# A change to a kernel

A Trainium2 kernel in raw Bass. Each change is traced through the code before it is run; then its result is given, and at the end why.

## The inputs

From the reference program:

~~~python
kernel_name = 'mk_decoder_postln_d1_seqx_r4_6172a6'
~~~

The reference program's inputs, by name, type and shape:

~~~text
x: float32 [1, 2048, 256]
ctx_1024: float32 [1, 1601, 256]
L0_attn_u: float32 [256, 16]
L0_attn_v: float32 [256, 16]
L0_attn_decay_logit: float32 [16]
L0_attn_alpha_logit: float32 [16]
L0_attn_k_base_gate_logit: float32 []
L0_attn_k_base_kernel: float32 [4]
L0_attn_proj_w: float32 [256, 256]
L0_attn_proj_b: float32 [256]
L0_attn_norm1_w: float32 [256]
L0_attn_norm2_w: float32 [256]
L0_attn_mlp_w1: float32 [256, 1024]
L0_attn_mlp_b1: float32 [1024]
L0_attn_mlp_w2: float32 [1024, 256]
L0_attn_mlp_b2: float32 [256]
L0_xattn_Wq: float32 [256, 256]
L0_xattn_Wk: float32 [256, 256]
L0_xattn_Wv: float32 [256, 256]
L0_xattn_gru_wi: float32 [768, 256]
L0_xattn_gru_wh: float32 [768, 256]
L0_xattn_gru_bi: float32 [768]
L0_xattn_gru_bh: float32 [768]
L0_xattn_slot_norm_w: float32 [256]
L0_xattn_input_norm_w: float32 [256]
L0_ffn_router_w: float32 [256, 8]
L0_ffn_router_b: float32 [8]
L0_ffn_expert_bias: float32 [8]
L0_ffn_w1: float32 [8, 256, 1024]
L0_ffn_b1: float32 [8, 1024]
L0_ffn_w2: float32 [8, 1024, 256]
L0_ffn_b2: float32 [8, 256]
~~~

## The kernel

This version passes the check below. Parts that the changes do not touch are left out, as marked.

~~~python
from contextlib import ExitStack
import concourse.bass as bass
from concourse import mybir
F32 = mybir.dt.float32
F32R = mybir.dt.float32r
I32 = mybir.dt.int32
ALU = mybir.AluOpType
ACT = mybir.ActivationFunctionType
AX_X = mybir.AxisListType.X
P = 128
T = 2048
D = 256
DH = D // P
NT = T // P
CH = 512
NC = T // CH
TPC = CH // P
# ... lines 18 to 22 left out
FT = F // P
M = 1601
MT = -(-M // P)
MROWS = [min(P, M - m * P) for m in range(MT)]
ITERS = 3
NE = 8
# ... lines 29 to 31 left out
NEWTON = 3
RSQRT_STEPS = 2 + 3 * NEWTON
def bc(ap, axis, n):
    return ap.unsqueeze(axis).broadcast_to([*ap.shape[:axis], n, *ap.shape[axis:]])
class Chain:
    def __init__(self, eng, sem, base=0):
        self.eng, self.sem, self.n, self.base = eng, sem, 0, base
    def step(self, ins):
        self.n += 1
        ins.then_inc(self.sem, 1)
        self.eng.wait_ge(self.sem, self.base + self.n)
    def mark(self, ins):
        self.n += 1
        ins.then_inc(self.sem, 1)
        return self.base + self.n
# ... lines 47 to 50 left out
        chain.step(v.scalar_tensor_tensor(out=tmp, in0=y, scalar=-0.5, in1=y, op0=ALU.mult, op1=ALU.mult))
        chain.step(v.tensor_tensor(tmp, tmp, x, ALU.mult))
        chain.step(v.scalar_tensor_tensor(out=y, in0=tmp, scalar=1.5, in1=y, op0=ALU.add, op1=ALU.mult))
def three_pass(pe, out, w_hi, w_lo, x_hi, x_lo, start, stop):
    pe.matmul(out, w_hi, x_lo, start=start, stop=False)
    pe.matmul(out, w_lo, x_hi, start=False, stop=False)
    return pe.matmul(out, w_hi, x_hi, start=False, stop=stop)
def decay_attention_and_mlp(nc, io, shared):
    ident, ones, sT = shared["ident"], shared["ones"], shared["sT"]
    with ExitStack() as ctx:
        def sb(name, shape, dt=F32):
            return ctx.enter_context(nc.sbuf_tensor(name, shape, dt))
        def sem(name):
            return ctx.enter_context(nc.semaphore(name))
        bank = [ctx.enter_context(nc.psum_tensor(f"a_bank{i}", [P, CH], F32)) for i in range(8)]
# ... lines 66 to 104 left out
        S = sb("a_S", [P, 4, D])
# ... lines 106 to 115 left out
        vchain, achain, gchain = sem("a_vchain"), sem("a_achain"), sem("a_gchain")
        squares, zeroed, gammas, expos, coef_ok = (sem(f"a_{n}") for n in ("squares", "zeroed", "gammas", "expos", "coef_ok"))
# ... lines 118 to 126 left out
        def chunk(c):
            return slice(c * CH, (c + 1) * CH)
# ... lines 129 to 193 left out
        def _(act):
# ... lines 195 to 238 left out
            def high_part(c):
                for h in range(DH):
                    act.wait_ge(hT_mm, DH * c + h + 1)
                    act.activation(hT_hi[:, h, chunk(c % 3)], bank[2 + (c % 2) * 2 + h][:], ACT.Copy,
                                   scale=cols[:, 2 + h:3 + h]).then_inc(hT_hi_ok, 1)
# ... lines 244 to 251 left out
            for c in range(NC):
                for f in range(FT):
# ... lines 254 to 257 left out
                    act.activation(g32[:, f % 2], bank[6 + f % 2][:], ACT.Gelu_apprx_tanh,
                                   bias=cols[:, 4 + f:5 + f]).then_inc(gelu_ok, 1)
# ... lines 260 to 272 left out
        def _(v):
# ... lines 274 to 303 left out
            for g in range(2):
# ... lines 305 to 307 left out
                sq = qk_sq[:, ts].rearrange("p t a r -> p (t a) r")
# ... lines 309 to 391 left out
        def _(pe):
# ... lines 393 to 402 left out
            for t in range(NT + 2):
                if t == 0:
                    pe.wait_ge(cats, 2)
                if t < NT:
# ... lines 407 to 409 left out
                    pe.transpose(bank[t % 2][0:96, P:2 * P], kcat[:, t].rearrange("p s r -> p (s r)"),
                                 ident[:]).then_inc(turned, 1)
# ... lines 412 to 472 left out
            for c in range(NC):
# ... lines 474 to 489 left out
                for j in range(TPC):
# ... lines 491 to 493 left out
                    for f in range(FT):
                        pe.wait_ge(g_ok, c * FT + f + 1)
                        last = three_pass(pe, bank[t % 2][:, 0:D], g_hi[:, f, j * P:(j + 1) * P], g_lo[:, f, j * P:(j + 1) * P],
                                          w2_hi[:, f], w2_lo[:, f], f == 0, f == FT - 1)
                    last.then_inc(y_mm, 1)
            turn_x1(NC - 2)
            turn_x1(NC - 1)
def cross_attention(nc, io, shared):
# ... lines 502 to 508 stand in the diff
        def sem(name, stack=ctx):
            return stack.enter_context(nc.semaphore("x_" + name))
        psum = ctx.enter_context(nc.psum_tensor("x_psum", [P, 8, CH], F32))
        bank = [psum[:, i] for i in range(8)]
        w1 = shared["w1"] = nc.alloc_sbuf_tensor_at("w1", [P, NE, DH, F], F32, offset=-(-nc.sbuf_base // 32) * 32)
        kq_hi = sb("x_kq_hi", [P, DH, M], F32R)
        kq_lo = sb("x_kq_lo", [P, DH, M], F32R)
        v_hi = sb("x_v_hi", [P, MT, D], F32R)
        v_lo = sb("x_v_lo", [P, MT, D], F32R)
        E_beside = NE * DH * F // HALF - -(-2 * (DH * M + MT * D) // HALF)
        E_first = sb("x_E_first", [P, E_beside, HALF])
        sb("x_gap", [P, NE * DH * F - 2 * (DH * M + MT * D) - E_beside * HALF])
# ... lines 521 to 523 left out
        wh_lo = sb("x_wh_lo", [P, DH, G], F32R)
        rs16 = sb("x_rs16", [P, MT])
        bias = sb("x_bias", [P, 4 * DH])
        def hs(h):
            return slice(h * P, (h + 1) * P)
        def chunk(c):
# ... lines 530 to 546 stand in the diff
                if self.reused(c):
                    act.wait_ge(stat_mm, g - 1)
                act.activation(self.sq[c % 2], sT[:, :, chunk(c)], ACT.Square).then_inc(sq_ok, 1)
            def add_squares(self, pool, g, c):
                sq = self.sq[c % 2]
                pool.wait_ge(sq_ok, g + 1)
                pool.tensor_tensor(sq[:, 0], sq[:, 0], sq[:, 1], ALU.add).then_inc(sum_ok, 1)
            def square_sums(self, pe, g, c):
                pe.wait_ge(sum_ok, g + 1)
                if self.reused(c):
                    pe.wait_ge(diag_ok, g - 1)
                for j in range(TPC):
                    last = pe.matmul(bank[4 + c % 2][:, j:j + 1], self.sq[c % 2][:, 0, j * P:(j + 1) * P], ones[:, 0:1],
                                     start=True, stop=True)
                last.then_inc(stat_mm, 1)
            def rms(self, v, k, g, c):
                tiles = slice(c * TPC, (c + 1) * TPC)
                v.wait_ge(stat_mm, g + 1)
                k.step(v.tensor_scalar(st[:, 0, tiles], bank[4 + c % 2][:, 0:TPC], 1.0 / D, EPS_RMS, ALU.mult, ALU.add))
# ... lines 566 to 596 stand in the diff
        e = sb("x_e", [P, 2, HALF])
        p_hi = sb("x_p_hi", [P, 2, HALF], F32R)
        p_lo = sb("x_p_lo", [P, 2, HALF], F32R)
        acc = sb("x_acc", [P, T])
        rw = sb("x_rw", [P, NT])
        mx = sb("x_mx", [P, 2, NC + 2])
        inv = sb("x_inv", [P, MT, 3])
# ... lines 604 to 618 stand in the diff
        Q = 2 * MT
        def turn(q):
# ... lines 621 to 630 stand in the diff
                    src = e[0:n, m % 2] if half == 0 else E[m][0:n]
# ... lines 632 to 639 stand in the diff
                def updates_hi(c):
                    act.wait_ge(u_ok, it * NC + c + 1)
                    if c >= 2:
# ... lines 643 to 677 stand in the diff
                take_updates(3)
                updates_hi(0)
                for c in range(NC):
                    after = (it + 1) * NC + c - 1
                    if c + 1 < NC:
                        updates_hi(c + 1)
                    if c >= 1:
                        act.wait_ge(s_ok, it * GH + DH * c + 1)
                        norm.squares(act, after, c - 1)
                    for h in range(DH):
                        i = c * DH + h
                        r, z, arg, new = (gates[i % 2][:, j] for j in range(4))
                        act.wait_ge(r_mm, it * GH + i + 1)
# ... lines 691 to 715 stand in the diff
                    src = e[0:n, m % 2] if half == 0 else E[m][0:n]
                    v.wait_ge(p_hi_ok, it * Q + q + 1)
                    if q >= 2:
                        v.wait_ge(upd_mm, it * Q + q - 1)
# ... lines 720 to 775 stand in the diff
                    v.wait_ge(u_hi_ok, it * NC + c + 1)
                    v.tensor_tensor(u_lo[c % 2], U[c], u_hi[c % 2].bitcast(F32), ALU.subtract).then_inc(u_lo_ok, 1)
                updates_lo(0)
                norm_updates(2)
                norm_updates(3)
                for c in range(NC):
                    after = (it + 1) * NC + c - 1
                    if c + 1 < NC:
                        updates_lo(c + 1)
                    for h in range(DH):
                        i = c * DH + h
                        r, z, arg, new = (gates[i % 2][:, j] for j in range(4))
                        s = sT[:, h, chunk(c)]
                        v.wait_ge(hn_mm, it * GH + i + 1)
                        v.wait_ge(r_ok, it * GH + i + 1)
# ... lines 791 to 797 stand in the diff
                        v.wait_ge(in_mm, it * GH + i + 1)
                        v.tensor_tensor(arg, arg, bank[3], ALU.add).then_inc(arg_ok, 1)
                        v.wait_ge(n_ok, it * GH + i + 1)
# ... lines 801 to 825 stand in the diff
                    pe.wait_ge(p_lo_ok, it * Q + q + 1)
                    for c in range(2):
                        for h in range(DH):
                            b = (4 if half == 0 else 0) + DH * c + h
# ... lines 830 to 869 stand in the diff
                    updates = [(wi_hi, wi_lo, u_hi[c % 2][:, k], u_lo[c % 2][:, k], k) for k in range(DH)]
                    steps = slots * ("s" in parts) + updates * ("u" in parts)
                    for i, (w_hi, w_lo, x_hi, x_lo, k) in enumerate(steps):
                        if x_hi is updates[0][2]:
                            pe.wait_ge(u_lo_ok, it * NC + c + 1)
                        last = three_pass(pe, bank[b], w_hi[:, k, cols], w_lo[:, k, cols], x_hi, x_lo,
                                          i == 0, i == len(steps) - 1)
# ... lines 877 to 887 stand in the diff
                        if i > 0:
                            pe.wait_ge(r_ok, it * GH + i)
# ... lines 890 to 896 stand in the diff
                            norm.square_sums(pe, after, c - 1)
# ... lines 898 to 906 stand in the diff
    G = 3 * D
    def sb(name, shape, dt=F32):
        return ctx.enter_context(nc.sbuf_tensor("y_" + name, shape, dt))
    def sem(name):
        return ctx.enter_context(nc.semaphore("y_" + name))
# ... lines 912 to 918 left out
    cols = sb("cols", [P, 2 * DH])
    bi = sb("bi", [P, 2 * 3 * DH])
    junk = sb("junk", [P, 2, D])
# ... lines 922 to 928 stand in the diff
    wkq_mm, wkq_ok, kq_mm, kq_hi_ok, kq_lo_ok = (sem(n) for n in ("wkq_mm", "wkq_ok", "kq_mm", "kq_hi_ok", "kq_lo_ok"))
    wi_mm, wi_hi_ok, wi_lo_ok, wh_hi_ok, wh_lo_ok = sem("wi_mm"), sem("wi_hi_ok"), sem("wi_lo_ok"), sem("wh_hi_ok"), sem("wh_lo_ok")
    FULL = MT - 1
    keys = [(h, c) for c in range(-(-M // CH)) for h in range(DH)]
    gru = [(h, n0, min(CH, G - n0)) for h in range(DH) for n0 in range(0, G, CH)]
    with nc.Block() as block:
        @block.sync
        def _(sp):
# ... lines 937 to 942 left out
            sp.dma_start(cx[0:MROWS[-1], FULL], io["ctx"][FULL * P:]).then_inc(ld_c, 16)
# ... lines 944 to 947 left out
        def _(pool):
            for c in range(FIRST):
                norm.add_squares(pool, c, c)
            pool.wait_ge(wh_hi_ok, 1)
            pool.tensor_tensor(wh_lo[:], whT[:], wh_hi[:].bitcast(F32), ALU.subtract).then_inc(wh_lo_ok, 1)
            pool.wait_ge(v_hi_ok, 2)
            pool.tensor_tensor(v_lo[:, VG[1]], v32[:, VG[1]], v_hi[:, VG[1]].bitcast(F32), ALU.subtract).then_inc(wh_lo_ok, 1)
            pool.wait_ge(wh_lo_ok, 2)
        @block.scalar
# ... lines 957 to 964 stand in the diff
                act.wait_ge(kq_mm, i + 1)
# ... lines 966 to 980 stand in the diff
            act.wait_ge(ld_g, 48)
            act.activation(wh_hi[:], whT[:], ACT.Copy).then_inc(wh_hi_ok, 1)
            act.wait_ge(v32_ok, MT)
            for g in range(2):
                act.activation(v_hi[:, VG[g]], v32[:, VG[g]], ACT.Copy).then_inc(v_hi_ok, 1)
            for i, (h, n0, n) in enumerate(gru):
                act.wait_ge(wi_mm, i + 1)
                act.activation(wi_hi[:, h, n0:n0 + n], bank[4 + i][:, 0:n], ACT.Copy,
                               scale=cols[:, h:h + 1]).then_inc(wi_hi_ok, 1)
        @block.vector
        def _(v):
            k = Chain(v, vchain)
            v.memset(cx[:, FULL], 0.0).then_inc(zeroed, 1)
            v.memset(st[:], 0.0).then_inc(s_ok, 1)
            v.wait_ge(s_ok, 1)
            norm.rms(v, k, 0, 0)
            norm.rms(v, k, 1, 1)
# ... lines 998 to 1001 left out
            def keys_lo(i):
                h, c = keys[i]
                n = min(CH, M - c * CH)
                v.wait_ge(kq_hi_ok, i + 1)
                v.scalar_tensor_tensor(out=kq_lo[:, h, c * CH:c * CH + n], in0=bank[KEY_BANKS[i % DEEP]][:, 0:n],
# ... lines 1007 to 1022 stand in the diff
            rsqrt_steps(v, k, rs[:], ss[:], tmp[:])
            for m in range(MT):
                v.tensor_scalar(v32[:, m], cx[:, m], rs[:, m:m + 1], None, ALU.mult).then_inc(v32_ok, 1)
            k.step(v.tensor_scalar(rs16[:], rs[:], float(D) ** -0.5, None, ALU.mult))
# ... lines 1027 to 1029 left out
            k.mark(v.tensor_tensor(v_lo[:, VG[0]], v32[:, VG[0]], v_hi[:, VG[0]].bitcast(F32), ALU.subtract))
            for i, (h, n0, n) in enumerate(gru):
                v.wait_ge(wi_hi_ok, i + 1)
                v.scalar_tensor_tensor(out=wi_lo[:, h, n0:n0 + n], in0=bank[4 + i][:, 0:n], scalar=cols[:, h:h + 1],
                                       in1=wi_hi[:, h, n0:n0 + n].bitcast(F32), op0=ALU.mult,
                                       op1=ALU.subtract).then_inc(wi_lo_ok, 1)
            k.mark(v.tensor_tensor(bias[:, 0:2 * DH], bi[:, 0:2 * DH], bi[:, 3 * DH:5 * DH], ALU.add))
            k.mark(v.tensor_copy(bias[:, 2 * DH:3 * DH], bi[:, 2 * DH:3 * DH]))
            k.step(v.tensor_copy(bias[:, 3 * DH:], bi[:, 5 * DH:]))
            dest["steps"] = k.n
        @block.tensor
        def _(pe):
            norm.square_sums(pe, 0, 0)
            norm.square_sums(pe, 1, 1)
# ... lines 1044 to 1048 left out
            norm.broadcast(pe, 0, 0)
            norm.square_sums(pe, 2, 2)
            pe.wait_ge(wkq_ok, DH)
            pe.wait_ge(ld_cT, 16)
            for i, (h, c) in enumerate(keys):
                if i == 1 or i == 3:
                    norm.broadcast(pe, (i + 1) // 2, (i + 1) // 2)
                n = min(CH, M - c * CH)
                if i >= DEEP:
                    pe.wait_ge(kq_lo_ok, i - DEEP + 1)
                for k in range(DH):
                    last = pe.matmul(bank[KEY_BANKS[i % DEEP]][:, 0:n], wkq[:, k, h * P:(h + 1) * P], cxT[:, k, c * CH:c * CH + n],
# ... lines 1061 to 1067 stand in the diff
                                     start=(k == 0), stop=(k == DH - 1))
                last.then_inc(wi_mm, 1)
SLOTS = 256
SH = SLOTS // P
TOP = 2
TILES = T * TOP // SLOTS + NE - 1
ROWS = TILES * SLOTS
PLACES = ROWS // P
assert PLACES <= P
SHIFT = SLOTS.bit_length() - 1
def layer_norm_factors(v, k, tiles, z, stats, mv, rs, tmp, nb, counted):
    sl = slice(tiles[0], tiles[-1] + 1)
    for t in tiles:
        mark = k.mark(v.bn_stats(stats[:, t], z[:, t]))
    v.wait_ge(k.sem, mark)
    for t in tiles:
        mark = k.mark(v.bn_aggr(mv[:, t], stats[:, t]))
    v.wait_ge(k.sem, mark)
    k.step(v.tensor_scalar(nb[:, sl], mv[:, sl, 1], EPS_LN, None, ALU.add))
    rsqrt_steps(v, k, rs[:, sl], nb[:, sl], tmp[:, sl])
    v.scalar_tensor_tensor(out=nb[:, sl], in0=mv[:, sl, 0], scalar=-1.0, in1=rs[:, sl], op0=ALU.mult,
                           op1=ALU.mult).then_inc(counted, 1)
def route(nc, io, shared):
    ident, ones, sT = shared["ident"], shared["ones"], shared["sT"]
    emap, token_of, row_of, gate = shared["emap"], shared["token_of"], shared["row_of"], shared["gate"]
    w2, b1, b2, ld_e = (shared[n] for n in ("w2", "b1", "b2", "ld_e"))
# ... lines 1094 to 1096 left out
    with ExitStack() as ctx:
        def sb(name, shape, dt=F32):
            return ctx.enter_context(nc.sbuf_tensor("r_" + name, shape, dt))
        def sem(name):
            return ctx.enter_context(nc.semaphore("r_" + name))
        bank = [ctx.enter_context(nc.psum_tensor(f"r_bank{i}", [P, CH], F32)) for i in range(8)]
# ... lines 1103 to 1107 left out
        rw = sb("rw", [P, DH, NE])
# ... lines 1109 to 1141 left out
        ld_r, consts, gchain, vchain = (sem(n) for n in ("ld_r", "consts", "gchain", "vchain"))
        turn_mm, z_ok, norm_ok, x2_ok, x2T_mm, x2T_ok, lg_mm, sub_ok, exp_ok = (
            sem(n) for n in ("turn_mm", "z_ok", "norm_ok", "x2_ok", "x2T_mm", "x2T_ok", "lg_mm", "sub_ok", "exp_ok"))
# ... lines 1145 to 1148 left out
        def _(sp):
# ... lines 1150 to 1153 left out
            sp.dma_start(rw[:], io["router_w"].rearrange("(c p) e -> p c e", p=P)).then_inc(ld_r, 16)
# ... lines 1155 to 1164 left out
        def _(pool):
# ... lines 1166 to 1172 left out
            pool.iota(row_i[:], pattern=[[T, TOP], [P, NT]], base=1, channel_multiplier=1).then_inc(consts, 1)
# ... lines 1174 to 1181 left out
            for q in range(4):
                ks = quarter(q)
# ... lines 1184 to 1204 left out
        def _(v):
            k = Chain(v, vchain)
            for c in range(NC):
                tiles = list(range(c * TPC, (c + 1) * TPC))
# ... lines 1209 to 1269 left out
            for g in range(4):
                ks = quarter(g)
# ... lines 1272 to 1327 left out
def experts(nc, io, shared):
    ident, sT, emap = shared["ident"], shared["sT"], shared["emap"]
    token_of, row_of = shared["token_of"], shared["row_of"]
    w1, w2, b1, b2, ld_e = (shared[n] for n in ("w1", "w2", "b1", "b2", "ld_e"))
    FP = FT // 2
    with ExitStack() as ctx:
        def sb(name, shape, dt=F32):
            return ctx.enter_context(nc.sbuf_tensor("e_" + name, shape, dt))
        def sem(name):
            return ctx.enter_context(nc.semaphore("e_" + name))
        bank = [ctx.enter_context(nc.psum_tensor(f"e_bank{i}", [P, CH], F32)) for i in range(8)]
# ... lines 1339 to 1342 left out
        room = sT[:].rearrange("p c (a n) -> p (c a) n", n=CH)
# ... lines 1344 to 1410 left out
        def _(act):
# ... lines 1412 to 1418 left out
            def body(i, slot, n, first=False, last=False):
# ... lines 1420 to 1425 left out
                for f in range(FP):
# ... lines 1427 to 1429 left out
                    for a in range(2):
                        act.activation(g32[f % 2][:, a], bank[1 + f % 2][:, a * SLOTS:(a + 1) * SLOTS], ACT.Gelu,
                                       bias=b1[:, bass.ds(ex * FT + (2 * f + a), 1)]).then_inc(g32_ok, 1)
# ... lines 1433 to 1539 left out
def combine(nc, io, shared):
    gate, x2, yk, ld_back = shared["gate"], shared["rows_back"], shared["results_back"], shared["ld_back"]
    with ExitStack() as ctx:
        def sb(name, shape, dt=F32):
            return ctx.enter_context(nc.sbuf_tensor("c_" + name, shape, dt))
        def sem(name):
            return ctx.enter_context(nc.semaphore("c_" + name))
        stats, mv = sb("stats", [P, NT, 6]), sb("mv", [P, NT, 2])
        nb, rs, tmp = sb("nb", [P, NT]), sb("rs", [P, NT]), sb("tmp", [P, NT])
        vchain, gated, summed, norm_ok, out_ok, stored = (sem(n) for n in ("vchain", "gated", "summed", "norm_ok", "out_ok", "stored"))
        loaded, BEFORE = shared["loaded"], 16
        block = ctx.enter_context(nc.Block())
        def chunk(c):
            return slice(c * TPC, (c + 1) * TPC)
# ... lines 1554 to 1596 left out
def program(nc, io):
    with ExitStack() as ctx:
        def sb(name, shape, dt=F32):
            return ctx.enter_context(nc.sbuf_tensor(name, shape, dt))
        shared = {"ident": sb("ident", [P, P]), "ones": sb("ones", [P, P]), "sT": sb("sT", [P, DH, T])}
        shared["loaded"] = [ctx.enter_context(nc.semaphore(f"loaded{c}")) for c in range(NC)]
        decay_attention_and_mlp(nc, io, shared)
        shared |= {"ld_e": ctx.enter_context(nc.semaphore("ld_e"))}
# ... lines 1605 to 1650 left out
~~~

## The check

Each version is built for the chip and then run in the instruction-level simulator with its race detector on. The run must end, and the outputs must be finite and agree with the reference within bounds. A version can fail by a data race, a semaphore race, a deadlock, NaN or inf, wrong values, a read of memory that it has not written, or a refusal by the build. The simulator fills memory that was never written with NaN and refuses most reads of bytes that still belong to an earlier tile.

## Change 1, to the kernel above

~~~diff
--- before.py
+++ after.py
@@ -502,7 +502,7 @@
     ident, ones, sT = shared["ident"], shared["ones"], shared["sT"]
     HALF = T // 2
     G = 3 * D
-    V_STEPS, v_steps = NC * (1 + RSQRT_STEPS) + MT * (NC + 2) + 2 + NC * DH * 2, []
+    V_STEPS, v_steps = NC * (1 + RSQRT_STEPS) + MT + 2 + NC * DH * 2, []
     with ExitStack() as ctx:
         def sb(name, shape, dt=F32, stack=ctx):
             return stack.enter_context(nc.sbuf_tensor(name, shape, dt))
@@ -530,17 +530,23 @@
             return slice(c * CH, (c + 1) * CH)
         sn_hi = sb("x_sn_hi", [P, DH, T], F32R)
         sn_lo = sb("x_sn_lo", [P, DH, T], F32R)
-        diag = sb("x_diag", [P, 2, CH])
+        rsB = sb("x_rsB", [P, T])
         st = sb("x_st", [P, 3, NT])
-        (sq_ok, sum_ok, stat_mm, diag_ok, bc_mm, prod_ok, sn_hi_ok, sn_lo_ok, s_ok, vchain) = (
-            sem(n) for n in ("sq_ok", "sum_ok", "stat_mm", "diag_ok", "bc_mm", "prod_ok", "sn_hi_ok", "sn_lo_ok", "s_ok", "vchain"))
-        def factors(v, values, slot, counted, tiles):
+        (sq_ok, sum_ok, stat_mm, diag_ok, bc_mm, rsB_ok, s_hi_ok, s_lo_ok, s_ok, vchain) = (
+            sem(n) for n in ("sq_ok", "sum_ok", "stat_mm", "diag_ok", "bc_mm", "rsB_ok", "s_hi_ok", "s_lo_ok", "s_ok", "vchain"))
+        def factors(v, diag, values, slot, counted, tiles):
             for j, t in enumerate(tiles):
-                last = v.tensor_scalar(diag[:, slot, j * P:(j + 1) * P], ident[:], values[:, t:t + 1], None, ALU.mult)
+                last = v.tensor_scalar(diag[slot][:, j * P:(j + 1) * P], ident[:], values[:, t:t + 1], None, ALU.mult)
             last.then_inc(counted, 1)
+        def slots_hi(act, c):
+            act.activation(sn_hi[:, :, chunk(c)], sT[:, :, chunk(c)], ACT.Copy).then_inc(s_hi_ok, 1)
+        def slots_lo(v, g, c):
+            v.wait_ge(s_hi_ok, g + 1)
+            v.tensor_tensor(sn_lo[:, :, chunk(c)], sT[:, :, chunk(c)], sn_hi[:, :, chunk(c)].bitcast(F32),
+                            ALU.subtract).then_inc(s_lo_ok, 1)
         class SlotNorm:
-            def __init__(self, sq, u32, first=False):
-                self.sq, self.u32, self.first = sq, u32, first
+            def __init__(self, sq, diag, first=False):
+                self.sq, self.diag, self.first = sq, diag, first
             def reused(self, c):
                 return not (self.first and c < 2)
             def squares(self, act, g, c):
@@ -566,31 +572,22 @@
                 rsqrt_steps(v, k, st[:, 1, tiles], st[:, 0, tiles], st[:, 2, tiles])
                 if self.reused(c):
                     v.wait_ge(bc_mm, g - 1)
-                factors(v, st[:, 1], c % 2, diag_ok, range(c * TPC, (c + 1) * TPC))
+                factors(v, self.diag, st[:, 1], c % 2, diag_ok, range(c * TPC, (c + 1) * TPC))
             def broadcast(self, pe, g, c):
                 pe.wait_ge(diag_ok, g + 1)
                 if self.reused(c):
-                    pe.wait_ge(prod_ok, g - 1)
-                pe.matmul(bank[6 + c % 2], ones[:], diag[:, c % 2], start=True, stop=True).then_inc(bc_mm, 1)
-            def normed(self, v, g, c):
-                v.wait_ge(bc_mm, g + 1)
-                if self.reused(c):
-                    v.wait_ge(sn_hi_ok, g - 1)
-                    v.wait_ge(sn_lo_ok, g - 1)
-                v.tensor_tensor(self.u32[c % 2], sT[:, :, chunk(c)], bc(bank[6 + c % 2], 1, DH), ALU.mult).then_inc(prod_ok, 1)
-            def normed_hi(self, act, g, c):
-                act.wait_ge(prod_ok, g + 1)
-                act.activation(sn_hi[:, :, chunk(c)], self.u32[c % 2], ACT.Copy).then_inc(sn_hi_ok, 1)
-            def normed_lo(self, v, g, c):
-                v.wait_ge(sn_hi_ok, g + 1)
-                v.tensor_tensor(sn_lo[:, :, chunk(c)], self.u32[c % 2], sn_hi[:, :, chunk(c)].bitcast(F32),
-                                ALU.subtract).then_inc(sn_lo_ok, 1)
+                    pe.wait_ge(rsB_ok, g - 1)
+                pe.matmul(bank[6 + c % 2], ones[:], self.diag[c % 2], start=True, stop=True).then_inc(bc_mm, 1)
+            def keep(self, act, g, c):
+                act.wait_ge(bc_mm, g + 1)
+                act.activation(rsB[:, chunk(c)], bank[6 + c % 2], ACT.Copy).then_inc(rsB_ok, 1)
         with ExitStack() as pre:
             first_sq = sb("y_sq", [P, 2, DH, CH], stack=pre)
-            first_u32 = sb("y_u32", [P, 2, DH, CH], stack=pre)
-            first = SlotNorm([first_sq[:, i] for i in range(2)], [first_u32[:, i] for i in range(2)], first=True)
+            first_diag = sb("y_diag", [P, 2, CH], stack=pre)
+            first = SlotNorm([first_sq[:, i] for i in range(2)], [first_diag[:, i] for i in range(2)], first=True)
             dest = dict(kq_hi=kq_hi, kq_lo=kq_lo, v_hi=v_hi, v_lo=v_lo, wi_hi=wi_hi, wi_lo=wi_lo, wh_hi=wh_hi,
-                        wh_lo=wh_lo, rs16=rs16, bias=bias, norm=first, st=st, s_ok=s_ok, prod_ok=prod_ok, vchain=vchain)
+                        wh_lo=wh_lo, rs16=rs16, bias=bias, norm=first, st=st, s_ok=s_ok, rsB_ok=rsB_ok, vchain=vchain,
+                        slots_hi=slots_hi, slots_lo=slots_lo)
             prepare_context(nc, io, pre, bank, dest)
         E_rest = sb("x_E_rest", [P, MT - E_beside, HALF])
         E = [E_first[:, m] for m in range(E_beside)] + [E_rest[:, m] for m in range(MT - E_beside)]
@@ -604,15 +601,16 @@
         room = E_rest[:].rearrange("p m (a n) -> p (m a) n", n=CH)
         gates = [room[:, 4 + 4 * i:8 + 4 * i] for i in range(2)]
         sq = [room[:, 12 + DH * i:12 + DH * (i + 1)] for i in range(2)]
-        u32 = [room[:, 16 + DH * i:16 + DH * (i + 1)] for i in range(2)]
+        norm_diag = [room[:, 18 + i] for i in range(2)]
+        row_diag = [E_first[:, 0, chunk(i)] for i in range(2)]
         U = [e[:, c].rearrange("p (h n) -> p h n", h=DH) for c in range(2)] + [room[:, DH * c:DH * (c + 1)] for c in range(2)]
         u_hi = [p_hi[:, i].rearrange("p (h n) -> p h n", h=DH) for i in range(2)]
         u_lo = [p_lo[:, i].rearrange("p (h n) -> p h n", h=DH) for i in range(2)]
-        norm = SlotNorm(sq, u32)
-        (score_mm, neg_ok, exp_ok, inv_ok, p_hi_ok, p_lo_ok, acc_ok, upd_mm) = (
-            sem(n) for n in ("score_mm", "neg_ok", "exp_ok", "inv_ok", "p_hi_ok", "p_lo_ok", "acc_ok", "upd_mm"))
-        (U_ok, s_hi_ok, s_lo_ok, row_mm, rdiag_ok, rbc_mm, u_ok, u_hi_ok, u_lo_ok) = (
-            sem(n) for n in ("U_ok", "s_hi_ok", "s_lo_ok", "row_mm", "rdiag_ok", "rbc_mm", "u_ok", "u_hi_ok", "u_lo_ok"))
+        norm = SlotNorm(sq, norm_diag)
+        (score_mm, scaled, neg_ok, exp_ok, inv_ok, p_hi_ok, p_lo_ok, acc_ok, upd_mm) = (
+            sem(n) for n in ("score_mm", "scaled", "neg_ok", "exp_ok", "inv_ok", "p_hi_ok", "p_lo_ok", "acc_ok", "upd_mm"))
+        (U_ok, row_mm, rdiag_ok, rbc_mm, u_ok, u_hi_ok, u_lo_ok) = (
+            sem(n) for n in ("U_ok", "row_mm", "rdiag_ok", "rbc_mm", "u_ok", "u_hi_ok", "u_lo_ok"))
         (r_mm, z_mm, hn_mm, in_mm, r_ok, z_ok, hr_ok, arg_ok, n_ok) = (
             sem(n) for n in ("r_mm", "z_mm", "hn_mm", "in_mm", "r_ok", "z_ok", "hr_ok", "arg_ok", "n_ok"))
         GH = NC * DH
@@ -621,10 +619,17 @@
             if q < MT - 1:
                 return 0, q
             return {MT - 1: (1, 0), MT: (0, MT - 1)}.get(q, (1, q - MT))
+        LAST = NC - 1
+        opening = [(0, 0), (0, 1), (0, 2), (1, 0), (1, 1), (1, 2), (0, 3), (2, 0), (2, 1), (1, 3), (2, 2), (2, 3)]
+        multiplied = opening + [(m, c) for m in range(3, MT) for c in range(NC)]
+        taken = [(0, 0), (0, 1), (0, 2), (1, 0), (1, 1), (1, 2), (0, 3), (1, 3)] + [(m, c) for m in range(2, MT) for c in range(NC)]
+        score_no = {mc: i + 1 for i, mc in enumerate(multiplied)}
+        scaled_no = {mc: i + 1 for i, mc in enumerate(taken)}
+        SCORES = MT * NC
         block = ctx.enter_context(nc.Block())
         @block.scalar
         def _(act):
-            with act.Fori(0, ITERS) as it:
+            for it in range(ITERS):
                 def weights_hi(q):
                     half, m = turn(q)
                     n = MROWS[m]
@@ -632,8 +637,6 @@
                     if q >= 2:
                         act.wait_ge(upd_mm, it * Q + q - 1)
                     act.activation(p_hi[0:n, q % 2], src, ACT.Copy, scale=inv[0:n, m, 2:3]).then_inc(p_hi_ok, 1)
-                def slots_hi(c):
-                    act.activation(sn_hi[:, :, chunk(c)], sT[:, :, chunk(c)], ACT.Copy).then_inc(s_hi_ok, 1)
                 def take_updates(c):
                     b = 4 + DH * c if c < 2 else DH * (c - 2)
                     act.activation(U[c], psum[:, b:b + DH], ACT.Copy).then_inc(U_ok, 1)
@@ -643,35 +646,28 @@
                         act.wait_ge(in_mm, it * GH + DH * (c - 1))
                     act.activation(u_hi[c % 2], U[c], ACT.Copy).then_inc(u_hi_ok, 1)
                 act.wait_ge(s_ok, it * GH + 1)
-                norm.squares(act, it * NC + NC - 1, NC - 1)
-                norm.normed_hi(act, it * NC + NC - 1, NC - 1)
+                norm.squares(act, it * NC + LAST, LAST)
+                slots_hi(act, LAST)
+                norm.keep(act, it * NC + LAST, LAST)
                 for m in range(MT):
                     n = MROWS[m]
+                    act.wait_ge(neg_ok, it * MT + m + 1)
+                    for half in range(2):
+                        scores = e[0:n, m % 2] if half == 0 else E[m][0:n]
+                        act.activation(scores, scores, ACT.Exp, bias=inv[0:n, m, 0:1],
+                                       accum_out=mx[0:n, m % 2, NC + half:NC + half + 1]).then_inc(exp_ok, 1)
                     if m == MT - 1:
                         weights_hi(MT - 1)
-                    act.wait_ge(neg_ok, it * MT + m + 1)
-                    if m == 0:
-                        act.wait_ge(sn_lo_ok, it * NC + NC)
-                    for half in range(2):
-                        if half == 0 and m >= 2:
-                            act.wait_ge(acc_ok, it * MT * NC + (m - 2) * NC + 2)
-                            act.wait_ge(p_lo_ok, it * Q + m - 1)
-                        out = e[0:n, m % 2] if half == 0 else E[m][0:n]
-                        act.activation(out, psum[0:n, 2 * half:2 * half + 2].rearrange("p a n -> p (a n)"), ACT.Exp,
-                                       bias=inv[0:n, m, 0:1], scale=rs16[0:n, m:m + 1],
-                                       accum_out=mx[0:n, m % 2, NC + half:NC + half + 1]).then_inc(exp_ok, 1)
                     act.wait_ge(inv_ok, it * MT + m + 1)
                     weights_hi(m if m < MT - 1 else MT)
                 for m in range(1, MT):
                     weights_hi(MT + m)
                     if m == 2:
                         act.wait_ge(upd_mm, it * Q + MT + 1)
-                        act.wait_ge(acc_ok, (it + 1) * MT * NC)
+                        act.wait_ge(acc_ok, (it + 1) * MT * 2)
                         act.wait_ge(p_lo_ok, it * Q + MT + 1)
                     if 2 <= m < 4:
                         take_updates(m - 2)
-                    elif 4 <= m < 4 + NC:
-                        slots_hi(m - 4)
                 act.wait_ge(upd_mm, (it + 1) * Q)
                 act.wait_ge(p_lo_ok, (it + 1) * Q)
                 take_updates(2)
@@ -691,25 +687,29 @@
                         if i >= 2:
                             act.wait_ge(s_ok, it * GH + i)
                         act.activation(r, bank[1], ACT.Sigmoid, bias=bias[:, h:h + 1]).then_inc(r_ok, 1)
+                        if c >= 1 and h == 0:
+                            slots_hi(act, c - 1)
                         if c >= 1 and h == 1:
-                            norm.normed_hi(act, after, c - 1)
+                            norm.keep(act, after, c - 1)
                         act.wait_ge(z_mm, it * GH + i + 1)
                         act.activation(z, bank[2], ACT.Sigmoid, bias=bias[:, DH + h:DH + h + 1]).then_inc(z_ok, 1)
                         act.wait_ge(arg_ok, it * GH + i + 1)
                         act.activation(new, arg, ACT.Tanh, bias=bias[:, 2 * DH + h:2 * DH + h + 1]).then_inc(n_ok, 1)
         @block.vector
         def _(v):
-            with v.Fori(0, ITERS) as it:
+            for it in range(ITERS):
                 k = Chain(v, vchain, it * V_STEPS + dest["steps"])
-                def add_weights(m, c):
+                def add_weights(m):
                     n = MROWS[m]
-                    src = e[0:n, m % 2, chunk(c)] if c < 2 else E[m][0:n, chunk(c - 2)]
-                    if m == 0:
-                        v.tensor_scalar(acc[0:n, chunk(c)], src, inv[0:n, m, 2:3], None, ALU.mult).then_inc(acc_ok, 1)
-                    else:
-                        v.wait_ge(acc_ok, it * MT * NC + (m - 1) * NC + c + 1)
-                        v.scalar_tensor_tensor(out=acc[0:n, chunk(c)], in0=src, scalar=inv[0:n, m, 2:3],
-                                               in1=acc[0:n, chunk(c)], op0=ALU.mult, op1=ALU.add).then_inc(acc_ok, 1)
+                    for half in range(2):
+                        src = e[0:n, m % 2] if half == 0 else E[m][0:n]
+                        total = acc[0:n, half * HALF:(half + 1) * HALF]
+                        if m == 0:
+                            v.tensor_scalar(total, src, inv[0:n, m, 2:3], None, ALU.mult).then_inc(acc_ok, 1)
+                        else:
+                            v.wait_ge(acc_ok, it * MT * 2 + (m - 1) * 2 + half + 1)
+                            v.scalar_tensor_tensor(out=total, in0=src, scalar=inv[0:n, m, 2:3], in1=total,
+                                                   op0=ALU.mult, op1=ALU.add).then_inc(acc_ok, 1)
                 def weights_lo(q):
                     half, m = turn(q)
                     n = MROWS[m]
@@ -720,56 +720,67 @@
                     v.scalar_tensor_tensor(out=p_lo[0:n, q % 2], in0=src, scalar=inv[0:n, m, 2:3],
                                            in1=p_hi[0:n, q % 2].bitcast(F32), op0=ALU.mult,
                                            op1=ALU.subtract).then_inc(p_lo_ok, 1)
-                norm.rms(v, k, it * NC + NC - 1, NC - 1)
-                for m in range(MT):
+                def scale(m, c):
                     n = MROWS[m]
-                    for c in range(NC):
-                        if m == 0 and c == 1:
-                            norm.normed(v, it * NC + NC - 1, NC - 1)
-                        if m == 0 and c == 2:
-                            norm.normed_lo(v, it * NC + NC - 1, NC - 1)
-                        v.wait_ge(score_mm, it * MT * NC + m * NC + c + 1)
-                        mark = k.mark(v.tensor_reduce(mx[0:n, m % 2, c:c + 1], bank[c][0:n], AX_X, ALU.max))
-                        if c == 0 and m >= 1:
-                            weights_lo(m - 1)
-                        if c == 1 and m == MT - 1:
-                            weights_lo(MT - 1)
-                    v.wait_ge(vchain, mark)
-                    k.step(v.tensor_reduce(inv[0:n, m, 0:1], mx[0:n, m % 2, 0:NC], AX_X, ALU.max))
-                    v.tensor_scalar(inv[0:n, m, 0:1], inv[0:n, m, 0:1], rs16[0:n, m:m + 1], -1.0,
-                                    ALU.mult, ALU.mult).then_inc(neg_ok, 1)
-                    if m >= 1:
-                        for c in range(NC):
-                            add_weights(m - 1, c)
+                    out = e[0:n, m % 2, chunk(c)] if c < 2 else E[m][0:n, chunk(c - 2)]
+                    v.wait_ge(score_mm, it * SCORES + score_no[m, c])
+                    if c == LAST and m == 0:
+                        v.wait_ge(rsB_ok, it * NC + NC)
+                    v.tensor_tensor_reduce(out, bank[c][0:n], rsB[0:n, chunk(c)], rs16[0:n, m:m + 1], -3e38,
+                                           ALU.mult, ALU.max, mx[0:n, m % 2, c:c + 1]).then_inc(scaled, 1)
+                def negated_max(m):
+                    n = MROWS[m]
+                    v.wait_ge(scaled, it * SCORES + max(scaled_no[m, c] for c in range(NC)))
+                    v.tensor_reduce(inv[0:n, m, 0:1], mx[0:n, m % 2, 0:NC], AX_X, ALU.max, negate=True).then_inc(neg_ok, 1)
+                def inverse_sum(m):
+                    n = MROWS[m]
                     v.wait_ge(exp_ok, it * Q + 2 * m + 2)
                     k.step(v.tensor_tensor(inv[0:n, m, 1:2], mx[0:n, m % 2, NC:NC + 1], mx[0:n, m % 2, NC + 1:NC + 2], ALU.add))
                     v.reciprocal(inv[0:n, m, 2:3], inv[0:n, m, 1:2]).then_inc(inv_ok, 1)
+                    v.wait_ge(inv_ok, it * MT + m + 1)
+                scale(0, 0)
+                scale(0, 1)
+                slots_lo(v, it * NC + LAST, LAST)
+                scale(0, 2)
+                scale(1, 0)
+                norm.rms(v, k, it * NC + LAST, LAST)
+                scale(1, 1)
+                scale(1, 2)
+                scale(0, 3)
+                negated_max(0)
+                scale(1, 3)
+                inverse_sum(0)
+                negated_max(1)
+                weights_lo(0)
+                add_weights(0)
+                inverse_sum(1)
+                for m in range(2, MT):
+                    for c in range(NC):
+                        scale(m, c)
+                        if c == 0:
+                            weights_lo(m - 1)
+                    negated_max(m)
+                    add_weights(m - 1)
+                    inverse_sum(m)
+                weights_lo(MT - 1)
                 weights_lo(MT)
                 def norm_updates(c):
                     v.wait_ge(U_ok, it * NC + c + 1)
                     v.wait_ge(rbc_mm, it * NC + c + 1)
                     v.tensor_tensor(U[c], U[c], bc(bank[4 + c], 1, DH), ALU.mult).then_inc(u_ok, 1)
-                def slots_lo(c):
-                    v.wait_ge(s_hi_ok, it * NC + c + 1)
-                    v.tensor_tensor(sn_lo[:, :, chunk(c)], sT[:, :, chunk(c)], sn_hi[:, :, chunk(c)].bitcast(F32),
-                                    ALU.subtract).then_inc(s_lo_ok, 1)
                 for m in range(1, MT):
                     weights_lo(MT + m)
                     if m == 1:
-                        for c in range(NC):
-                            add_weights(MT - 1, c)
-                    if 4 <= m < 4 + NC:
-                        slots_lo(m - 4)
-                    if m == 7:
+                        add_weights(MT - 1)
+                    if m == 8:
                         v.wait_ge(row_mm, it + 1)
                         k.step(v.tensor_scalar(rw[:], bank[4][:, 0:NT], EPS_RMS, None, ALU.add))
                         k.step(v.reciprocal(rw[:], rw[:]))
-                        factors(v, rw, 0, rdiag_ok, range(0, TPC))
-                    if m in (8, 10, 11):
-                        c = {8: 1, 10: 2, 11: 3}[m]
+                    if 8 <= m < 8 + NC:
+                        c = m - 8
                         if c >= 2:
                             v.wait_ge(rbc_mm, it * NC + c - 1)
-                        factors(v, rw, c % 2, rdiag_ok, range(c * TPC, (c + 1) * TPC))
+                        factors(v, row_diag, rw, c % 2, rdiag_ok, range(c * TPC, (c + 1) * TPC))
                     if m in (11, 12):
                         norm_updates(m - 11)
                 def updates_lo(c):
@@ -791,7 +802,7 @@
                         v.scalar_tensor_tensor(out=arg, in0=bank[0], scalar=bias[:, 3 * DH + h:3 * DH + h + 1], in1=r,
                                                op0=ALU.add, op1=ALU.mult).then_inc(hr_ok, 1)
                         if c >= 1 and h == 1:
-                            norm.normed_lo(v, after, c - 1)
+                            slots_lo(v, after, c - 1)
                         if c >= 1 and h == 0:
                             norm.rms(v, k, after, c - 1)
                         v.wait_ge(hr_ok, it * GH + i + 1)
@@ -801,25 +812,23 @@
                         k.step(v.tensor_tensor(s, s, new, ALU.subtract))
                         k.step(v.tensor_tensor(s, s, z, ALU.mult))
                         v.tensor_tensor(s, s, new, ALU.add).then_inc(s_ok, 1)
-                        if c >= 1 and h == 0:
-                            norm.normed(v, after, c - 1)
                 v_steps.append(k.n)
         @block.sync
         def _(sp):
             sp.wait_ge(upd_mm, ITERS * Q)
             sp.wait_ge(p_lo_ok, ITERS * Q)
-            sp.wait_ge(acc_ok, ITERS * MT * NC)
+            sp.wait_ge(acc_ok, ITERS * MT * 2)
             for e in range(NE):
                 sp.dma_start(w1[:, e], io["w1"][e].rearrange("(c p) f -> p c f", p=P)).then_inc(shared["ld_e"], 16)
         @block.gpsimd
         def _(pool):
-            with pool.Fori(0, ITERS) as it:
+            for it in range(ITERS):
                 norm.add_squares(pool, it * NC + NC - 1, NC - 1)
                 for c in range(NC - 1):
                     norm.add_squares(pool, (it + 1) * NC + c, c)
         @block.tensor
         def _(pe):
-            with pe.Fori(0, ITERS) as it:
+            for it in range(ITERS):
                 def update(q):
                     half, m = turn(q)
                     n = MROWS[m]
@@ -830,40 +839,44 @@
                             last = three_pass(pe, bank[b], v_hi[0:n, m, hs(h)], v_lo[0:n, m, hs(h)],
                                               p_hi[0:n, q % 2, chunk(c)], p_lo[0:n, q % 2, chunk(c)], m == 0, m == MT - 1)
                     last.then_inc(upd_mm, 1)
-                for m in range(MT):
+                def score(m, c):
                     n = MROWS[m]
                     ks = slice(m * P, m * P + n)
-                    for c in range(NC):
-                        if m == 0:
-                            if c == 1:
-                                norm.square_sums(pe, it * NC + NC - 1, NC - 1)
-                            if c == 2:
-                                norm.broadcast(pe, it * NC + NC - 1, NC - 1)
-                            pe.wait_ge(sn_lo_ok, it * NC + c + 1)
-                        elif c % 2 == 0:
-                            pe.wait_ge(exp_ok, it * Q + 2 * (m - 1) + c // 2 + 1)
-                        for h in range(DH):
-                            last = three_pass(pe, bank[c][0:n], kq_hi[:, h, ks], kq_lo[:, h, ks],
-                                              sn_hi[:, h, chunk(c)], sn_lo[:, h, chunk(c)], h == 0, h == DH - 1)
-                        last.then_inc(score_mm, 1)
-                    if m >= 1:
-                        update(m - 1)
-                pe.wait_ge(exp_ok, (it + 1) * Q)
+                    if m == 0:
+                        pe.wait_ge(s_lo_ok, it * NC + c + 1)
+                    else:
+                        pe.wait_ge(scaled, it * SCORES + scaled_no[m - 1, c])
+                    for h in range(DH):
+                        last = three_pass(pe, bank[c][0:n], kq_hi[:, h, ks], kq_lo[:, h, ks],
+                                          sn_hi[:, h, chunk(c)], sn_lo[:, h, chunk(c)], h == 0, h == DH - 1)
+                    last.then_inc(score_mm, 1)
+                for i, (m, c) in enumerate(multiplied):
+                    score(m, c)
+                    if (m, c) == (1, 1):
+                        norm.square_sums(pe, it * NC + LAST, LAST)
+                    if (m, c) == (0, 3):
+                        norm.broadcast(pe, it * NC + LAST, LAST)
+                    if c == LAST and m >= 2:
+                        update(m - 2)
+                update(MT - 2)
+                pe.wait_ge(scaled, (it + 1) * SCORES)
                 update(MT - 1)
                 update(MT)
                 def row_broadcast(c):
                     pe.wait_ge(rdiag_ok, it * NC + c + 1)
-                    pe.matmul(bank[4 + c], ones[:], diag[:, c % 2], start=True, stop=True).then_inc(rbc_mm, 1)
+                    pe.matmul(bank[4 + c], ones[:], row_diag[c % 2], start=True, stop=True).then_inc(rbc_mm, 1)
                 for m in range(1, MT):
                     update(MT + m)
-                    if m == 5:
-                        pe.wait_ge(acc_ok, (it + 1) * MT * NC)
+                    if m == 3:
+                        pe.wait_ge(acc_ok, (it + 1) * MT * 2)
                         pe.wait_ge(U_ok, it * NC + 2)
-                        for t in range(NT):
+                    if 3 <= m < 3 + NC:
+                        for t in range((m - 3) * TPC, (m - 2) * TPC):
                             last = pe.matmul(bank[4][:, t:t + 1], acc[:, t * P:(t + 1) * P], ones[:, 0:1], start=True, stop=True)
-                        last.then_inc(row_mm, 1)
-                    if m in (8, 9, 11, 12):
-                        row_broadcast((8, 9, 11, 12).index(m))
+                        if m == 2 + NC:
+                            last.then_inc(row_mm, 1)
+                    if m >= 9:
+                        row_broadcast(m - 9)
                 def gate(b, e_from, h, c, parts, counted):
                     cols = slice(e_from * D + h * P, e_from * D + (h + 1) * P)
                     slots = [(wh_hi, wh_lo, sn_hi[:, k, chunk(c)], sn_lo[:, k, chunk(c)], k) for k in range(DH)]
@@ -877,11 +890,10 @@
                     last.then_inc(counted, 1)
                 for c in range(NC):
                     after = (it + 1) * NC + c - 1
-                    pe.wait_ge(s_lo_ok, it * NC + c + 1)
                     for h in range(DH):
                         i = c * DH + h
                         if i == 0:
-                            pe.wait_ge(U_ok, (it + 1) * NC)
+                            pe.wait_ge(U_ok, it * NC + 3)
                         else:
                             pe.wait_ge(hr_ok, it * GH + i)
                         gate(0, 2, h, c, "s", hn_mm)
@@ -890,7 +902,9 @@
                         gate(1, 0, h, c, "su", r_mm)
                         if c >= 1 and h == 1:
                             norm.broadcast(pe, after, c - 1)
-                        if i > 0:
+                        if i == 0:
+                            pe.wait_ge(U_ok, (it + 1) * NC)
+                        else:
                             pe.wait_ge(z_ok, it * GH + i)
                         gate(2, 1, h, c, "su", z_mm)
                         if c >= 1 and h == 0:
@@ -898,9 +912,10 @@
                         if i > 0:
                             pe.wait_ge(arg_ok, it * GH + i)
                         gate(3, 2, h, c, "u", in_mm)
+                pe.wait_ge(hr_ok, (it + 1) * GH)
+                pe.wait_ge(r_ok, (it + 1) * GH)
                 pe.wait_ge(z_ok, (it + 1) * GH)
-                pe.wait_ge(arg_ok, (it + 1) * GH)
-    assert v_steps == [V_STEPS], v_steps
+    assert v_steps == [V_STEPS] * ITERS, v_steps
 def prepare_context(nc, io, ctx, bank, dest):
     kq_hi, kq_lo, v_hi, v_lo = (dest[n] for n in ("kq_hi", "kq_lo", "v_hi", "v_lo"))
     wi_hi, wi_lo, wh_hi, wh_lo, rs16, bias = (dest[n] for n in ("wi_hi", "wi_lo", "wh_hi", "wh_lo", "rs16", "bias"))
@@ -922,7 +937,8 @@
     ss, rs, tmp = sb("ss", [P, MT]), sb("rs", [P, MT]), sb("tmp", [P, MT])
     ld_w, ld_c, ld_cT, ld_g, zeroed = sem("ld_w"), sem("ld_c"), sem("ld_cT"), sem("ld_g"), sem("zeroed")
     squares, v32_ok, v_hi_ok = sem("squares"), sem("v32_ok"), sem("v_hi_ok")
-    norm, st, s_ok, prod_ok, vchain = (dest[n] for n in ("norm", "st", "s_ok", "prod_ok", "vchain"))
+    norm, st, s_ok, rsB_ok, vchain = (dest[n] for n in ("norm", "st", "s_ok", "rsB_ok", "vchain"))
+    slots_hi, slots_lo = dest["slots_hi"], dest["slots_lo"]
     FIRST = NC - 1
     KEY_BANKS, DEEP = (2, 3, 0, 1), 4
     VG = (slice(0, 8), slice(8, MT))
@@ -957,8 +973,10 @@
         def _(act):
             norm.squares(act, 0, 0)
             norm.squares(act, 1, 1)
-            norm.normed_hi(act, 0, 0)
+            slots_hi(act, 0)
             norm.squares(act, 2, 2)
+            slots_hi(act, 1)
+            slots_hi(act, 2)
             def keys_hi(i):
                 h, c = keys[i]
                 n = min(CH, M - c * CH)
@@ -966,15 +984,16 @@
                 act.activation(kq_hi[:, h, c * CH:c * CH + n], bank[KEY_BANKS[i % DEEP]][:, 0:n], ACT.Copy,
                                scale=cols[:, DH + h:DH + h + 1]).then_inc(kq_hi_ok, 1)
             keys_hi(0)
-            norm.normed_hi(act, 1, 1)
+            norm.keep(act, 0, 0)
             keys_hi(1)
+            norm.keep(act, 1, 1)
             act.wait_ge(ld_c, 32)
             for m in range(MT):
                 if m >= 2:
                     act.wait_ge(squares, m - 1)
                 act.activation(junk[:, m % 2], cx[:, m], ACT.Square, accum_out=ss[:, m:m + 1]).then_inc(squares, 1)
             keys_hi(2)
-            norm.normed_hi(act, 2, 2)
+            norm.keep(act, 2, 2)
             keys_hi(3)
             for i in range(4, len(keys)):
                 keys_hi(i)
@@ -1007,16 +1026,13 @@
                                        scalar=cols[:, DH + h:DH + h + 1],
                                        in1=kq_hi[:, h, c * CH:c * CH + n].bitcast(F32),
                                        op0=ALU.mult, op1=ALU.subtract).then_inc(kq_lo_ok, 1)
-            norm.normed(v, 0, 0)
-            norm.normed_lo(v, 0, 0)
+            slots_lo(v, 0, 0)
             norm.rms(v, k, 2, 2)
             keys_lo(0)
-            norm.normed(v, 1, 1)
-            norm.normed_lo(v, 1, 1)
+            slots_lo(v, 1, 1)
             keys_lo(1)
             keys_lo(2)
-            norm.normed(v, 2, 2)
-            norm.normed_lo(v, 2, 2)
+            slots_lo(v, 2, 2)
             keys_lo(3)
             v.wait_ge(squares, MT)
             k.step(v.tensor_scalar(ss[:], ss[:], 1.0 / D, EPS_RMS, ALU.mult, ALU.add))
@@ -1061,7 +1077,7 @@
                                      start=(k == 0), stop=(k == DH - 1))
                 last.then_inc(kq_mm, 1)
             pe.wait_ge(ld_g, 48)
-            pe.wait_ge(prod_ok, FIRST)
+            pe.wait_ge(rsB_ok, FIRST)
             for i, (h, n0, n) in enumerate(gru):
                 for k in range(DH):
                     last = pe.matmul(bank[4 + i][:, 0:n], wv[:, k, h * P:(h + 1) * P], wiT[:, k, n0:n0 + n],
~~~

### Trace

1. Hunks in order.
- V_STEPS: MT chain steps replace MT*(NC+2).
- `x_diag` goes, `x_rsB` [P,2048] comes; `slots_hi`/`slots_lo` fill sn_hi/sn_lo from raw sT; `keep` copies bank 6/7 to rsB.
- `norm_diag` lies in room slots 18, 19; `row_diag` lies in `E_first[:, 0]`.
- `multiplied` and `taken` number the semaphores score_mm and scaled.
- Act: exp in place on e/E, `slots_hi`, `keep`. Loops become Python ranges.
- Vector: `scale`, `negated_max`, `inverse_sum`, whole-half `add_weights`, row factors at m=8..11.
- Sync: only the acc_ok count changes.
- PE: `score`, update lag, row sums at m=3..6, `row_broadcast` at m>=9, U_ok waits, closing waits.
- `prepare_context`: keeps and slots replace normed; PE waits rsB_ok.

2. Chain count. `rms` gives 1+11 steps four times, `inverse_sum` 13, the row part 2, the gates 4*2*2=16. V_STEPS = 48+13+2+16, and `negated_max` increments neg_ok, not the chain. The assert holds.

3. Score order. PE issues (0,0),(0,1),(0,2),(1,0),(1,1),(1,2),(0,3),(2,0),(2,1),(1,3),(2,2),(2,3). Vector takes (0,0),(0,1),(0,2),(1,0),(1,1),(1,2),(0,3),(1,3), then m=2 on, which is exactly `taken`. score(1,0) waits scaled 1; score(2,0) waits scaled_no[1,0]=4; score(1,3) waits scaled_no[0,3]=7; score(2,3) waits 8. scale(1,3) waits score_no=10. Does it cycle? score(1,3) needs scale(0,3), which needs rsB_ok 4, so `keep`, so the broadcast that PE issues right after score(0,3), so diag_ok from `rms`, which precedes scale(1,1). `rms` needs square_sums, issued after score(1,1), which needs only scaled_no[0,1]=2. No cycle.

4. update(0) writes banks 4 to 7, which `rms` (bank 5) and `keep` (bank 7) read. It waits p_lo_ok 1, which follows exp(0), neg_ok, scale(0,3) and rsB_ok 4. Ordered. A middle trip: weights_lo(3), after scale(4,0), waits upd_mm 2, that is update(1), which PE issues after score(3,3); that waits scaled(2,3), already issued. At the end weights_lo(12) waits upd_mm 11, update(10), issued after score(12,3). No deadlock.

5. Does scale(m) overwrite e[m%2] too early? scale(2,0) writes e[0]; weights_lo(0) waited for p_hi_ok 1 before it, and weights_lo(0) and add_weights(0) come before the reciprocal whose inv_ok inverse_sum(1) waits for. scale(3,0) follows weights_lo(1), add_weights(1) and the inv_ok wait of inverse_sum(2). Closed; the mx slots follow the same pattern, since exp(2) waits neg_ok 3, issued after inverse_sum(0).

6. rsB chunks 0 to 2 are read by scale(0..2) with no rsB_ok wait. In the first trip prepare's `pe.wait_ge(rsB_ok, FIRST)` and the end of its Block precede. In later trips keep(2) sits at c=3, h=1 in ACT's queue, before the Tanh that raises n_ok for i=7, which vector waits for; the Trainium skill gives ACT as strict FIFO. Ordered.

7. sn_hi rewritten at c, h=0: ACT has waited `s_ok >= it*GH + DH*c + 1`, behind in_mm of the previous chunk, so the gates that read chunk c-1 are over. The dropped s_lo_ok wait in the gates is covered by score(0,c) in the same trip.

8. Gate banks. gate(0) and gate(1) use banks 0 and 1, emptied by take_updates(2), which is U_ok it*NC+3; gate(2) waits all four. The closing waits cover banks 0, 1, 2; bank 3, formerly by arg_ok, is first rewritten by score(0,3), which waits s_lo_ok it*NC+4, raised by vector after the last arg add. Closed.

9. Operands and aliases. `tensor_tensor_reduce` has one PSUM tensor (bank), SBUF rsB and a [P,1] pointer, which the Trainium skill's limit of one PSUM tensor input allows; its argument order cannot be checked from the printed lines. norm_diag slots 18, 19 are E[12]; scale(12,·) comes far after rsB_ok 4. sq[1] is E[10], read by square_sums before `rms` proceeds. SBUF: rsB 8 KiB replaces diag 4 KiB; in `pre`, u32 8 KiB becomes diag 4 KiB. The total cannot be formed.

10. Row part. Row sums reach bank 4 at m=3..6 after U_ok +2 and acc_ok. Vector at m=8 reads bank 4, then writes `row_diag[0]`; m=9 writes `row_diag[1]`; m=10 waits rbc_mm 1, m=11 waits rbc_mm 2. PE broadcasts c=0..3 at m=9..12, each after update(MT+m). Writing E[0] is safe within the trip: weights_lo(12) waited for ACT's read of E[0], and vector's own reads, the add's included, are covered by the `k.step` waits at m=8. Next trip's scale(0,2) follows norm_updates, which waited rbc_mm. Closed for trips 0 and 1.

11. Who else writes `E_first[:, 0]`? `w1` is placed at the rounded SBUF base just before kq_hi, kq_lo, v_hi, v_lo, E_first and x_gap, whose sizes sum to NE*DH*F floats, so w1 covers E_first. The floats before it are 2*(2*1601+13*256)=13060. `room` needs index 19, so MT-E_beside is 10 and E_beside 3, which matches F=1024. w1[:, e] is then 2048 floats; `row_diag[1]` is about floats 13572 to 14083, inside e=6 (12288 to 14335). The old `x_diag` was outside w1.

12. What holds the w1 loads back? The sync block has only
`sp.wait_ge(upd_mm, ITERS * Q)`, `sp.wait_ge(p_lo_ok, ITERS * Q)`, `sp.wait_ge(acc_ok, ITERS * MT * 2)`.
Q is 26, so upd_mm 78 is raised by update(25) of the last trip. PE's m=12 body is `update(MT + m)` and then `if m >= 9: row_broadcast(m - 9)`: row_broadcast(3) is issued after that increment and reads `row_diag[1]`. Broadcasts 0 to 2 precede update(25). Vector's writes precede weights_lo(25), hence p_lo_ok 78. Is there an rbc_mm wait on sync? None. Nothing orders the last broadcast's read before the DMA's write for e=6.

13. Weighing. Slots, scores, gates and bank hand-overs close; the argument order of the reduce and the space total stay unproved. The fault met is the last trip's row_broadcast(3) read of `E_first[:, 0]` against the w1 load into the same bytes, unordered on every schedule, even where timing happens to keep the data right. The forecast is that the race detector reports a data race between the tensor engine's read and the sync queue's DMA write.

Verdict before the run: it fails with a data race (chance of passing: 6 in 100).

### Result

The version failed with a data race.

~~~text
RaceCondition: Single-core race (core 0)
WRITE(w1_2629) without proper synchronization with prior op READ(x_E_first) which is PE instruction #3428, but this WRITE is only synchronized with PE instructions through #3427. The current op is SDMA packets on HWDGE queue of SP (qSPDynamicHW) engines 0,1,2,3,4,5,6,7,8,9,10,11,12,13,14,15 (#23 on engine 0).
Prior Instruction I-8345 :  PE Matmult wait:S[x_rdiag_ok]>=12 out=[dt.float32@x_psum_set+3584:[[4096, 128], [1, 512]]] in=[dt.float32@x_E_first_set+512:[[3072, 128], [1, 512]], dt.float32@ones_set:[[128, 128], [1, 128]]] start_tensor_calc=True stop_tensor_calc=True tile_size=(128, 128) tile_position=(0, 0)  update:S[x_rbc_mm]++1
Current Instruction I-5358 :  SP DMACopy out=[dt.float32@w1_2629_set+12288:[[16384, 128], [1024, 2], [1, 1024]]] in=[dt.float32@in_w1_set+1572864:[[1024, 128], [131072, 2], [1, 1024]]] queue=qSPDynamicHW mode=Copy oob_is_err=True cce_op=AluOpType.bypass single_packet=False ant_dge_precooked=True  update:S[ld_e]+=16
~~~

## Trying a fix

Step 12 found it: the WRITE is the `w1` load for e=6 (offset 12288), and PE #3428, waiting `x_rdiag_ok` >= 12, is the last `row_broadcast(3)`, reading `row_diag[1]`. The sync queue must also count all ITERS * NC = 12 `rbc_mm` increments before its loads.

~~~diff
--- before.py
+++ after.py
@@ -819,4 +819,5 @@
             sp.wait_ge(p_lo_ok, ITERS * Q)
             sp.wait_ge(acc_ok, ITERS * MT * 2)
+            sp.wait_ge(rbc_mm, ITERS * NC)
             for e in range(NE):
                 sp.dma_start(w1[:, e], io["w1"][e].rearrange("(c p) f -> p c f", p=P)).then_inc(shared["ld_e"], 16)
~~~

Each trip raises `rbc_mm` four times, so 12 is reached only when the last broadcast has completed; Vector's writes to `row_diag` precede it through `rdiag_ok`. Nothing that raises `rbc_mm` waits for the loads, so no cycle arises, and no space is added. What remains is a fault that the early stop hid, in the last trip's gates or a later stage; the earlier trips already ran, so it weighs little. Chance of passing: 88 in 100.

The patched version passed the check.

The run confirms that one wait on `rbc_mm` lets the whole change pass; the patched version was not run on a chip. The patch cures the fault and orders more than the fault needs: the loads for e=0 to 5 and e=7, which do not touch `row_diag`, now also wait for the last broadcast. By the printed layout the wait could stand before the e=6 load alone; no run tested that.

## Why change 1 failed

The rule is the message's: a write must be synchronized with an earlier read of the same bytes. Before the change the same late broadcast read `x_diag`, a tile of its own outside `w1`, so the sync queue's three waits did not have to cover it.

On a chip (not run) nothing orders the two either, and the Trainium skill's overview calls unsynced access to the same memory a real hazard. Since the matmul is ready when the loads start and six loads come first, damage is unlikely; it is unclear.

The trace in hindsight. The forecast before the first run was right. Steps 11 and 12 decided it, and they hold. Step 11's E_beside of 3 was inferred from the room index and F=1024; the row pitch 3072 in the message confirms it. Step 9 left the argument order of `tensor_tensor_reduce` and the space total open; the patched version, which differs by one wait, settles both for this check.

To carry over. When a change moves a scratch buffer into a region that a later load overwrites, recheck that the load's waits cover the last reader of the scratch, including a reader issued after the increment that the load waits for.
